# A change to a kernel

A Trainium2 kernel in raw Bass. Each change is traced through the code before it is run; then its result is given, and at the end why.

## The inputs

The reference program's inputs, by name, type and shape:

~~~text
x: float32 [32, 64, 256]
ctx_2048: float32 [32, 64, 256]
L0_xattn_Wh: float32 [2, 128, 128]
L0_xattn_wg_w: float32 [256, 256]
L0_xattn_wo_w: float32 [256, 256]
L0_xattn_gn_gamma: float32 [256]
L0_xattn_gn_beta: float32 [256]
L0_ffn_gate_w: float32 [16, 256]
L0_ffn_w_gate: float32 [16, 176, 256]
L0_ffn_w_up: float32 [16, 176, 256]
L0_ffn_w_down: float32 [16, 256, 176]
L1_ffn_gate_w: float32 [16, 256]
L1_ffn_expert_up_w: float32 [16, 352, 256]
L1_ffn_expert_down_w: float32 [16, 256, 176]
L1_ffn_shared_up_w: float32 [704, 256]
L1_ffn_shared_down_w: float32 [256, 352]
~~~

## The kernel

This version passes the check below. Parts that the changes do not touch are left out, as marked.

~~~python
from contextlib import ExitStack
import numpy as np
import concourse.bass as bass
from concourse import mybir
F32 = mybir.dt.float32
F32R = mybir.dt.float32r
BF16 = mybir.dt.bfloat16
ALU = mybir.AluOpType
ACT = mybir.ActivationFunctionType
AX = mybir.AxisListType.X
P = 128
B, S, D = 32, 64, 256
TOK = B * S
NT = TOK // P
DK = D // P
BLK = 512
NBLK = TOK // BLK
TPB = BLK // P
E = 16
HID = 176
SHARED = 352
EXPERT_SLABS = E * HID // P
NM = (EXPERT_SLABS, -(-(E * HID + SHARED) // P))
ROWS = 16
HALF = P // ROWS
HALF_SLABS = HID // ROWS
TOPK = (6, 4)
GROUPS, TOPG = 4, 2
HEADS, HD = 16, 16
RH = 2
PAIRS = HEADS // 2
HPH = HEADS // DK
SPREAD_ACT = 5
VW = 2 * (HD + 1)
WCOLS = 3 * DK * P
LN_EPS, GN_EPS = 1e-5, 1e-3
MASKED = -10000.0
RAW, UNROLL = 4, 4
PREP_STEPS = 13
STATS_FROM = 9
PREP_FROM = (8, 7)
PIECES = 2
def retention_mixture_layers(nc, x_d, ctxT_d, ctxV_d, wh_d, wg_d, wo_d, gamma_d, beta_d, router_d,
                             w0_d, w1_d, sel_d, identf_d, identb_d, dmask_d, dup_d, head_mask_d,
                             cbig_d, floor_d, out_d):
    w_d = (w0_d, w1_d)
    with ExitStack() as ctx:
        def sb(name, shape, dt=F32):
            return ctx.enter_context(nc.sbuf_tensor(name, shape, dt))
        def sem(name):
            return ctx.enter_context(nc.semaphore(name))
        x = sb("x", [P, NT, D])
        ident = sb("ident", [P, P])
        identb = sb("identb", [P, P], BF16)
        mean_var = sb("mean_var", [P, 4, NT, 2])
        var_eps = sb("var_eps", [P, 4, NT])
        rstd = sb("rstd", [P, 4, NT])
        minus_half = sb("minus_half", [P, NT])
        stats = sb("stats", [P, NT, 6])
        xn = sb("xn", [P, 2, 2, D])
        x_hi = sb("x_hi", [P, 2, DK, BLK], F32R)
        x_lo = sb("x_lo", [P, 2, DK, BLK], F32R)
# ... lines 63 to 72 left out
        def pair_of(at, width):
            return work[:, at:at + 2 * width].rearrange("p (s n) -> p s n", s=2)
        vt, gate, gate_g, gate_b, yn, wy, wyT = (pair_of(2 * D * n, D) for n in range(7))
        sg, sgc, h = (pair_of(2 * BLK * n, BLK) for n in range(3))
# ... lines 77 to 79 left out
        def until_values(width):
            free_at[0] += width
            return val_buf[:, free_at[0] - width:free_at[0]]
        wh = until_values(RH * P).rearrange("p (h n) -> p h n", h=RH)
        wg = until_values(DK * D).rearrange("p (k n) -> p k n", k=DK)
# ... lines 85 to 95 left out
        gn_rstd = sb("gn_rstd", [P, 2])
        head_mask = sb("head_mask", [P, HPH])
        cbig = sb("cbig", [P, BLK], BF16)
        floor = sb("floor", [P, S])
# ... lines 100 to 116 left out
        gmask = sb("gmask", [P, TPB, GROUPS])
        cw = sb("cw", [P, TPB, E])
        cwp = sb("cwp", [P, TPB, P], BF16)
        cwT = sb("cwT", [P, BLK], BF16)
        weights = sb("weights", [P, 2, E // HALF, BLK])
        one = sb("one", [P, BLK])
        w_raw = sb("w_raw", [P, RAW, WCOLS])
        sel = sb("sel", [P, E // HALF, P], BF16)
        w_hi = sb("w_hi", [P, 2, WCOLS], F32R)
        w_lo = sb("w_lo", [P, 2, WCOLS], F32R)
        h_hi = sb("h_hi", [P, 2, BLK], F32R)
        h_lo = sb("h_lo", [P, 2, BLK], F32R)
        psum = ctx.enter_context(nc.psum_tensor("psum", [P, 8, 512], F32))
        bank = [psum[:, i, :] for i in range(8)]
        prep_bank = bank[5]
        def tr_bank(ln, t):
            if ln == 0:
                return bank[t % 2][:, 0:D]
            if ln == 2:
                return bank[0][:, 0:D]
            return bank[0][:, D:2 * D] if (ln, t // TPB) == (3, 0) else prep_bank[:, 0:D]
        def sum_bank(b):
            return psum[:, 6:8, :] if b + 1 < NBLK else psum[:, 2:4, :]
        def logits_at(ln, j):
            at = bank[1] if (ln, j) == (3, 0) else prep_bank
            return at[:, PAIRS * VW:PAIRS * VW + TPB * E].rearrange("p (t e) -> p t e", t=TPB)
        def cwT_at(ln, j):
            if (ln, j) == (3, 0):
                return bank[0].bitcast(BF16)[:, BLK:2 * BLK]
            return prep_bank.bitcast(BF16)[:, 0:BLK]
        x_in = [sem(f"x_in{j}") for j in range(NBLK)]
        ident_in, consts_in, ctx_in, attw_in, vals_in = (sem(n) for n in ("ident_in", "consts_in", "ctx_in", "attw_in", "vals_in"))
        var_ready, rstd_ready, xn_ready, tr_done, tr_evac = (
            [sem(f"{n}{ln}") for ln in range(4)]
            for n in ("var_ready", "rstd_ready", "xn_ready", "tr_done", "tr_evac"))
        memset_done, tr_hi = sem("memset_done"), sem("tr_hi")
        q_done, k_done, q_evac, k_evac, ret_scores, ret_attn, ret_dup, ret_diag = (
            sem(n) for n in ("q_done", "k_done", "q_evac", "k_evac", "ret_scores", "ret_attn", "ret_dup", "ret_diag"))
        v_done, v_evac, g_done, g_relu, gates_ready, o_done, gn_var, gn_ready, wy_ready, wyT_done, wyT_evac, \
            proj_done, x_added = (sem(n) for n in (
                "v_done", "v_evac", "g_done", "g_relu", "gates_ready", "o_done", "gn_var", "gn_ready", "wy_ready",
                "wyT_done", "wyT_evac", "proj_done", "x_added"))
        router_split, logits_done, z_ready, ez_ready, cwp_ready, cwT_done, cwT_evac, weights_done, weights_ready = (
            sem(n) for n in ("router_split", "logits_done", "z_ready", "ez_ready", "cwp_ready", "cwT_done", "cwT_evac",
                             "weights_done", "weights_ready"))
        w_in = [sem(f"w_in{j}") for j in range(RAW)]
        up_hi, down_hi, up_split, down_split, gate_done, up_done, down_done = (
            sem(n) for n in ("up_hi", "down_hi", "up_split", "down_split", "gate_done", "up_done", "down_done"))
        silu_ready, sgc_ready, h_ready, h_hi_ready, h_lo_ready, y_evac, yT_done, y_added = (
            sem(n) for n in ("silu_ready", "sgc_ready", "h_ready", "h_hi_ready", "h_lo_ready", "y_evac",
                             "yT_done", "y_added"))
        keys_act, keys_pool, vals_clear, vals_ready, s_done, s_evac, smax_ready, shifted, probs_ready, pT_done, \
            pT_evac, pv_done, att_added = (sem(n) for n in (
                "keys_act", "keys_pool", "vals_clear", "vals_ready", "s_done", "s_evac", "smax_ready", "shifted",
                "probs_ready", "pT_done", "pT_evac", "pv_done", "att_added"))
        dve_chain, pool_chain, out_done = sem("dve_chain"), sem("pool_chain"), sem("out_done")
        STEPS = NBLK * sum(NM)
        def blocks(layer):
            return [(b, layer * NBLK * NM[0] + b * NM[layer]) for b in range(NBLK)]
        def over_steps(eng, layer, first, step):
            turns = (EXPERT_SLABS - PREP_STEPS - 1) // UNROLL
            peel = EXPERT_SLABS - 1 - turns * UNROLL
            for m in range(peel):
                step(first + m, m, first + m)
            with eng.Fori(0, turns) as turn:
                for u in range(UNROLL):
                    m = turn * UNROLL + (peel + u)
                    step(m + first, m, first + peel + u)
            for m in range(EXPERT_SLABS - 1, NM[layer]):
                step(first + m, m, first + m)
        def piece_of(k):
            n = B // (PIECES * NBLK)
            return slice(n * k, n * (k + 1))
        def keys_of(t, head):
            return keys[:, t % 2, :, :, head], ctxT[:, :, P * t:P * (t + 1)].rearrange("p g (b s) -> p g b s", b=2)
        def preparation(layer, b, m):
            return (2 * layer + 1, b + 1) if isinstance(m, int) and m < PREP_STEPS and b + 1 < NBLK else None
        def at_least(eng, semaphore, value):
            if not isinstance(value, int) or value > 0:
                eng.wait_ge(semaphore, value)
        block = ctx.enter_context(nc.Block())
        @block.sync
        def _(sp):
            sp.dma_start(ident[:], identf_d).then_inc(ident_in, 16)
            for j in range(NBLK):
                sp.dma_start(x[:, TPB * j:TPB * (j + 1), :],
                             x_d[BLK * j:BLK * (j + 1), :].rearrange("(t p) d -> p t d", p=P)).then_inc(x_in[j], 16)
            sp.dma_start(wh, wh_d).then_inc(attw_in, 16)
            sp.dma_start(ctxT[:], ctxT_d).then_inc(ctx_in, 16)
            for dst, src in ((wg, wg_d), (wo, wo_d), (gamma, gamma_d), (beta, beta_d),
                             (dmask, dmask_d), (dup, dup_d)):
                sp.dma_start(dst, src).then_inc(attw_in, 16)
            for dst, src in ((identb[:], identb_d), (sel[:], sel_d), (router[:], router_d), (head_mask[:], head_mask_d), (cbig[:], cbig_d),
                             (floor[:], floor_d)):
                sp.dma_start(dst, src).then_inc(consts_in, 16)
            sp.dma_start(ctxV[:].rearrange("p b i d -> p (b i d)"), ctxV_d).then_inc(vals_in, 16)
            def store(b):
                sp.wait_ge(y_added, NBLK + b + 1)
                sp.dma_start(out_d[BLK * b:BLK * (b + 1), :].rearrange("(t p) d -> p t d", p=P),
                             x[:, TPB * b:TPB * (b + 1), :]).then_inc(out_done, 16)
            def load(n, m, s):
                at_least(sp, down_split, n - (RAW - 1))
                sp.dma_start(w_raw[:, s % RAW, :], w_of[m]).then_inc(w_in[s % RAW], 16)
            for layer in range(2):
                w_of = w_d[layer]
                for b, first in blocks(layer):
                    over_steps(sp, layer, first, load)
                    if layer == 1 and b > 0:
                        store(b - 1)
            store(NBLK - 1)
            sp.wait_ge(out_done, 16 * NBLK)
        @block.gpsimd
        def _(pool):
            count = [0]
            def chain(ins):
                count[0] += 1
                ins.then_inc(pool_chain, 1)
                pool.wait_ge(pool_chain, count[0])
            def norm_scale(ln, j):
                t = slice(TPB * j, TPB * (j + 1))
                pool.wait_ge(var_ready[ln], j + 1)
                chain(pool.tensor_scalar(var_eps[:, ln, t], mean_var[:, ln, t, 1], LN_EPS, None, ALU.add))
                pool.tensor_tensor(rstd[:, ln, t], var_eps[:, ln, t], minus_half[:, t], ALU.pow).then_inc(rstd_ready[ln], 1)
            chain(pool.memset(minus_half[:], -0.5))
            pool.memset(attn_diag, 0.0).then_inc(memset_done, 1)
# ... lines 242 to 250 left out
            for t in range(NT):
                p = t % 2
                if t in (PREP_FROM[0], PREP_FROM[0] + TPB):
                    norm_scale(1, (t - PREP_FROM[0]) // TPB)
                pool.wait_ge(g_relu, t + 1)
                at_least(pool, wy_ready, t - 1)
# ... lines 257 to 262 left out
            def split_up(n, s):
                q, r, up = s % 2, s % RAW, slice(0, 2 * DK * P)
                pool.wait_ge(up_hi, n + 1)
                pool.tensor_tensor(w_lo[:, q, up], w_raw[:, r, up], w_hi[:, q, up], ALU.subtract) \
                    .then_inc(up_split, 1)
            def split_down(n, s):
                q, r, down = s % 2, s % RAW, slice(2 * DK * P, WCOLS)
                pool.wait_ge(down_hi, n + 1)
                pool.tensor_tensor(w_lo[:, q, down], w_raw[:, r, down], w_hi[:, q, down], ALU.subtract) \
                    .then_inc(down_split, 1)
            def values_piece(b, k):
                a, piece = k % 2, PIECES * b + k // 2
                rows, at, seqs = slice(S * a, S * (a + 1)), a * (HD + 1), piece_of(piece)
                pool.wait_ge(vals_clear, piece + 1)
                pool.wait_ge(vals_in, 16)
                pool.tensor_copy(vals[rows, seqs, :, at:at + HD], ctxV[rows, seqs]).then_inc(vals_ready, 1)
                pool.wait_ge(vals_ready, 2 * PIECES * b + k + 1)
            split_up(0, 0)
            for layer in range(2):
                for b, first in blocks(layer):
                    def step(n, m, s):
                        if not (isinstance(n, int) and n == STEPS - 1):
                            split_up(n + 1, s + 1)
                        split_down(n, s)
                        if isinstance(m, int) and m == EXPERT_SLABS - 1 and b + 2 < NBLK:
                            norm_scale(2 * layer + 1, b + 2)
                        if layer == 0 and isinstance(m, int) and 9 <= m < 9 + 2 * PIECES:
                            pool.wait_ge(down_split, n + 1)
                            values_piece(b, m - 9)
                    over_steps(pool, layer, first, step)
                if layer == 0:
                    def spread(t):
                        at_least(pool, s_done, t - 1)
                        for head in range(SPREAD_ACT, HPH):
                            dst, src = keys_of(t, head)
                            mask = head_mask[:, head:head + 1].unsqueeze(2).unsqueeze(3).broadcast_to([P, DK, 2, S])
                            last = pool.tensor_tensor(dst, src, mask, ALU.mult)
                        last.then_inc(keys_pool, 1)
                    norm_scale(2, 0)
                    spread(0)
                    for t in range(NT):
                        if t + 1 < NT:
                            spread(t + 1)
                        if t % TPB == 0 and t // TPB + 1 < NBLK:
                            norm_scale(2, t // TPB + 1)
                        if t in (PREP_FROM[1], PREP_FROM[1] + TPB):
                            norm_scale(3, (t - PREP_FROM[1]) // TPB)
                        pool.wait_ge(smax_ready, t + 1)
                        sc = probs[:, t % 2].rearrange("p (h k) -> p h k", h=HEADS)
# ... lines 312 to 314 left out
        def _(act):
            def high(ln, t):
                act.wait_ge(tr_done[ln], t + 1)
                cols = slice(P * (t % TPB), P * (t % TPB + 1))
                act.copy(x_hi[:, t // TPB % 2, :, cols],
                         tr_bank(ln, t).rearrange("p (k n) -> p k n", k=DK)).then_inc(tr_hi, 1)
            def router_exp(ln, j):
                act.wait_ge(z_ready, NBLK * (ln // 2) + j + 1)
                act.activation(ez[:], z[:], ACT.Exp).then_inc(ez_ready, 1)
            def combine_weights(ln, j):
                act.wait_ge(cwT_done, NBLK * (ln // 2) + j + 1)
                at_least(act, weights_done, NBLK * (ln // 2) + j)
                act.copy(cwT[:], cwT_at(ln, j)).then_inc(cwT_evac, 1)
            def spread_weights(ln, j):
                act.wait_ge(weights_done, NBLK * (ln // 2) + j + 1)
                act.copy(weights[:, j % 2], psum[:, 4:6, :]).then_inc(weights_ready, 1)
            def prepare(ln, j, m):
                if 1 <= m < 1 + TPB:
                    high(ln, TPB * j + m - 1)
                if m == 5:
                    router_exp(ln, j)
                if m == 11:
                    combine_weights(ln, j)
                if m == 12:
                    spread_weights(ln, j)
            def prepare_rest(ln):
                for m in range(11, PREP_STEPS):
                    prepare(ln, 0, m)
            def up_high(n, s):
                q, r, up = s % 2, s % RAW, slice(0, 2 * DK * P)
                act.wait_ge(w_in[r], (n - r) * (16 // RAW) + 16)
                at_least(act, up_done, n - 1)
                act.copy(w_hi[:, q, up], w_raw[:, r, up]).then_inc(up_hi, 1)
            for t in range(NT):
                act.wait_ge(tr_done[0], t + 1)
                act.copy(xT[:, :, P * t:P * (t + 1)],
                         tr_bank(0, t).rearrange("p (k n) -> p k n", k=DK)).then_inc(tr_evac[0], 1)
            for n in range(RH * NBLK):
                hd, j = n // NBLK, n % NBLK
                act.wait_ge(q_done, n + 1)
                act.copy(qT[:, hd, BLK * j:BLK * (j + 1)], bank[2 + n % 2]).then_inc(q_evac, 1)
            for i in range(NT + 3):
                if i < NT:
                    act.wait_ge(v_done, i + 1)
                    at_least(act, o_done, i - 1)
                    act.copy(vt[:, i % 2], bank[3][:, 0:D]).then_inc(v_evac, 1)
                    act.wait_ge(g_done, i + 1)
                    at_least(act, gates_ready, i - 1)
                    act.activation(gate[:, i % 2], bank[2][:, 0:D], ACT.Relu).then_inc(g_relu, 1)
                if i >= 3:
                    j = i - 3
                    act.wait_ge(wyT_done, j + 1)
                    at_least(act, proj_done, j - 1)
                    act.copy(wyT[:, j % 2], bank[4][:, 0:D]).then_inc(wyT_evac, 1)
                if PREP_FROM[0] < i:
                    prepare(1, 0, i - PREP_FROM[0] - 1)
                if i == NT // 2:
                    up_high(0, 0)
            def mixture(layer):
                def sum_to_sbuf(b, through):
                    act.wait_ge(down_done, through)
                    at_least(act, yT_done, NBLK * layer + b)
                    act.copy(ysb, psum[:, 6:8, :]).then_inc(y_evac, 1)
                for b, first in blocks(layer):
                    def step(n, m, s):
                        q, r, down = s % 2, s % RAW, slice(2 * DK * P, WCOLS)
                        if isinstance(m, int) and m == 1 and b > 0:
                            sum_to_sbuf(b - 1, first)
                        if not (isinstance(n, int) and n == STEPS - 1):
                            up_high(n + 1, s + 1)
                        act.wait_ge(gate_done, n + 1)
                        at_least(act, sgc_ready, n - 1)
                        act.activation(sg[:, q], bank[q], ACT.Silu).then_inc(silu_ready, 1)
                        at_least(act, down_done, n - 1)
                        act.copy(w_hi[:, q, down], w_raw[:, r, down]).then_inc(down_hi, 1)
                        if preparation(layer, b, m) and m != 5:
                            prepare(*preparation(layer, b, m), m)
                        act.wait_ge(h_ready, n + 1)
                        act.copy(h_hi[:, q], h[:, q]).then_inc(h_hi_ready, 1)
                        if preparation(layer, b, m) and m == 5:
                            prepare(*preparation(layer, b, m), m)
                    over_steps(act, layer, first, step)
                sum_to_sbuf(NBLK - 1, first + NM[layer])
            prepare_rest(1)
            mixture(0)
            act.wait_ge(yT_done, NBLK)
            def queries(t):
                act.wait_ge(tr_done[2], t + 1)
                at_least(act, s_done, t - 1)
                act.copy(q_t[:, t % 2], tr_bank(2, t).rearrange("p (k n) -> p k n", k=DK)).then_inc(tr_evac[2], 1)
            def spread(t):
                at_least(act, s_done, t - 1)
                for head in range(SPREAD_ACT):
                    dst, src = keys_of(t, head)
                    last = act.activation(dst, src, ACT.Copy, scale=head_mask[:, head:head + 1])
                last.then_inc(keys_act, 1)
            spread(0)
            queries(0)
            for i in range(NT + 2):
                if i >= 2:
                    j = i - 2
                    act.wait_ge(pT_done, j + 1)
                    at_least(act, pv_done, j - 1)
                    act.copy(probsT[:, j % 2], psum[:, 2:4, :].rearrange("p k n -> p (k n)")).then_inc(pT_evac, 1)
                if i + 1 < NT:
                    spread(i + 1)
                    queries(i + 1)
                if 1 <= i <= NT:
                    act.wait_ge(shifted, i)
                    act.activation(probs[:, (i - 1) % 2], probs[:, (i - 1) % 2], ACT.Exp).then_inc(probs_ready, 1)
                if PREP_FROM[1] <= i:
                    prepare(3, 0, i - PREP_FROM[1])
            prepare_rest(3)
            mixture(1)
        @block.vector
        def _(dve):
            count = [0]
            def chain(ins):
                count[0] += 1
                ins.then_inc(dve_chain, 1)
                dve.wait_ge(dve_chain, count[0])
            def norm_stats(ln, j):
                for t in range(TPB * j, TPB * (j + 1)):
                    last = dve.bn_stats(stats[:, t, :], x[:, t, :])
                chain(last)
                for t in range(TPB * j, TPB * (j + 1)):
                    last = dve.bn_aggr(mean_var[:, ln, t, :], stats[:, t, :])
                last.then_inc(var_ready[ln], 1)
            def tile_stats(ln, t):
                chain(dve.bn_stats(stats[:, t, :], x[:, t, :]))
                last = dve.bn_aggr(mean_var[:, ln, t, :], stats[:, t, :])
                if t % TPB == TPB - 1:
                    last.then_inc(var_ready[ln], 1)
            def normalise(ln, t):
                if t % TPB == 0:
                    dve.wait_ge(rstd_ready[ln], t // TPB + 1)
                at_least(dve, tr_done[ln], t - 1)
                dve.tensor_scalar(xn[:, ln % 2, t % 2], x[:, t, :], mean_var[:, ln, t, 0:1], rstd[:, ln, t:t + 1],
                                  ALU.subtract, ALU.mult).then_inc(xn_ready[ln], 1)
            def split_routers():
                chain(dve.tensor_copy(router_hi[:], router[:]))
                dve.tensor_tensor(router_lo[:], router[:], router_hi[:], ALU.subtract).then_inc(router_split, 1)
            def low(ln, t):
                dve.wait_ge(tr_hi, NT * (ln // 2) + t + 1)
                part, cols = t // TPB % 2, slice(P * (t % TPB), P * (t % TPB + 1))
                dve.tensor_tensor(x_lo[:, part, :, cols], tr_bank(ln, t).rearrange("p (k n) -> p k n", k=DK),
                                  x_hi[:, part, :, cols].bitcast(F32), ALU.subtract).then_inc(tr_evac[ln], 1)
            def over(a, n=E):
                return a.unsqueeze(2).broadcast_to([P, TPB, n])
            def router_shift(ln, j):
                dve.wait_ge(logits_done, NBLK * (ln // 2) + j + 1)
                chain(dve.tensor_reduce(zmax[:], logits_at(ln, j), AX, ALU.max))
                dve.tensor_tensor(z[:], logits_at(ln, j), over(zmax[:]), ALU.subtract).then_inc(z_ready, 1)
            scores = cand[:, :, 0:E]
            def router_softmax(ln, j):
                layer = ln // 2
                dve.wait_ge(ez_ready, NBLK * layer + j + 1)
                chain(dve.tensor_reduce(zsum[:], ez[:], AX, ALU.add))
                chain(dve.reciprocal(zrec[:], zsum[:]))
                chain(dve.tensor_tensor(scores, ez[:], over(zrec[:]), ALU.mult))
# ... lines 475 to 490 left out
            def router_choose(ln, j):
                layer = ln // 2
                width = E + 8 - TOPK[layer]
                for t in range(TPB):
                    last = dve.max(top[:, t, :], cand[:, t, 0:width])
                chain(last)
                for t in range(TPB):
                    last = dve.match_replace(left[:, t, 0:width], top[:, t, :], cand[:, t, 0:width], 0.0)
                chain(last)
                chain(dve.tensor_tensor(cw[:], scores, left[:, :, 0:E], ALU.subtract))
            def router_norm(ln, j):
                if ln // 2 == 1:
                    chain(dve.tensor_reduce(zsum[:], cw[:], AX, ALU.add))
                    chain(dve.tensor_scalar(zsum[:], zsum[:], 1e-20, None, ALU.add))
                    chain(dve.reciprocal(zrec[:], zsum[:]))
                    chain(dve.tensor_tensor(cw[:], cw[:], over(zrec[:]), ALU.mult))
            def router_parts(ln, j):
                at_least(dve, cwT_done, NBLK * (ln // 2) + j)
                parts = [cwp[:, :, E * k:E * (k + 1)] for k in range(3)]
                chain(dve.tensor_copy(parts[0], cw[:]))
                chain(dve.tensor_tensor(z[:], cw[:], parts[0], ALU.subtract))
                chain(dve.tensor_copy(parts[1], z[:]))
                dve.tensor_tensor(parts[2], z[:], parts[1], ALU.subtract).then_inc(cwp_ready, 1)
            router_stages = (router_softmax, router_groups, router_choose, router_norm, router_parts)
            def prepare(ln, j, m):
                if 1 <= m < 1 + TPB:
                    low(ln, TPB * j + m - 1)
                if m < TPB:
                    normalise(ln, TPB * j + m)
                if m == 5:
                    router_shift(ln, j)
                for at, stage in enumerate(router_stages):
                    if m == 6 + at:
                        stage(ln, j)
# ... lines 525 to 550 left out
            for i in range(NT + 3):
# ... lines 552 to 557 left out
                    dve.wait_ge(gates_ready, j + 1)
                    at_least(dve, wyT_done, j - 1)
                    chain(dve.tensor_tensor(wy[:, p], yn[:, p], gate_g[:, p], ALU.mult))
                    dve.tensor_tensor(wy[:, p], wy[:, p], gate_b[:, p], ALU.add).then_inc(wy_ready, 1)
                if i < NT:
                    p = i % 2
                    dve.wait_ge(o_done, i + 1)
                    chain(dve.bn_stats(gn_stats[:, p, :], bank[p][:, 0:D]))
                    at_least(dve, gn_ready, i - 1)
                    dve.bn_aggr(gn_mv[:, p, :], gn_stats[:, p, :]).then_inc(gn_var, 1)
                if i >= 3:
                    j = i - 3
                    dve.wait_ge(proj_done, j + 1)
                    dve.tensor_tensor(x[:, j, :], x[:, j, :], bank[6 + j % 2][:, 0:D], ALU.add).then_inc(x_added, 1)
                if PREP_FROM[0] - TPB <= i < PREP_FROM[0] + TPB:
                    dve.wait_ge(x_added, i - 3)
                    tile_stats(1, i - (PREP_FROM[0] - TPB))
                if PREP_FROM[0] <= i:
                    prepare(1, 0, i - PREP_FROM[0])
            def clear_values(piece):
                seqs = piece_of(piece)
                chain(dve.memset(vals[:, seqs], 0.0))
                for a in range(2):
                    rows, at = slice(S * a, S * (a + 1)), a * (HD + 1) + HD
                    last = dve.memset(vals[rows, seqs, :, at:at + 1], 1.0)
                last.then_inc(vals_clear, 1)
            def mixture(layer):
                def weight_of(b, m):
                    if not isinstance(m, int):
                        return weights[:, b % 2, 1]
                    return weights[:, b % 2, m // HALF_SLABS] if m < EXPERT_SLABS else one[:]
                def add_sum(b):
                    dve.wait_ge(yT_done, NBLK * layer + b + 1)
                    xs = x[:, TPB * b:TPB * (b + 1), :].rearrange("p (k t) d -> p k (t d)", k=2)
                    dve.tensor_tensor(xs, xs, sum_bank(b), ALU.add).then_inc(y_added, 1)
                for b, first in blocks(layer):
                    def step(n, m, s):
                        q = s % 2
                        if isinstance(m, int) and m == 1 and b > 0:
                            add_sum(b - 1)
                        dve.wait_ge(silu_ready, n + 1)
                        if isinstance(m, int) and m == 0:
                            dve.wait_ge(weights_ready, NBLK * layer + b + 1)
                        dve.tensor_tensor(sgc[:, q], sg[:, q], weight_of(b, m), ALU.mult).then_inc(sgc_ready, 1)
                        dve.wait_ge(up_done, n + 1)
                        dve.wait_ge(sgc_ready, n + 1)
                        dve.tensor_tensor(h[:, q], sgc[:, q], bank[2 + q], ALU.mult).then_inc(h_ready, 1)
                        if preparation(layer, b, m):
                            prepare(*preparation(layer, b, m), m)
                        if isinstance(m, int) and 0 <= m - STATS_FROM < TPB and b + 2 < NBLK:
                            tile_stats(2 * layer + 1, TPB * (b + 2) + m - STATS_FROM)
                        if layer == 0 and isinstance(m, int) and m in (7, 9):
                            clear_values(PIECES * b + (m - 7) // 2)
                        dve.wait_ge(h_hi_ready, n + 1)
                        at_least(dve, down_done, n - 1)
                        dve.tensor_tensor(h_lo[:, q], h[:, q], h_hi[:, q].bitcast(F32), ALU.subtract) \
                           .then_inc(h_lo_ready, 1)
                    over_steps(dve, layer, first, step)
                if layer == 0:
                    norm_stats(2, 0)
                    for t in range(2):
                        normalise(2, t)
                add_sum(NBLK - 1)
                dve.wait_ge(y_added, NBLK * (layer + 1))
            mixture(0)
            def heads(t):
                return probs[:, t % 2].rearrange("p (h k) -> p h k", h=HEADS)
            for i in range(NT + 2):
                if i < NT:
                    if i % TPB == 0 and i // TPB + 1 < NBLK:
                        norm_stats(2, i // TPB + 1)
                    if i + 2 < NT:
                        normalise(2, i + 2)
                    dve.wait_ge(s_done, i + 1)
                    at_least(dve, pT_done, i - 1)
                    src = psum[:, 4 + 2 * (i % 2):6 + 2 * (i % 2), :].rearrange("p k (h s) -> p (k h) s", s=S)
                    dve.scalar_tensor_tensor(out=heads(i), in0=src, scalar=HD ** -0.5,
                                             in1=floor[:].unsqueeze(1).broadcast_to([P, HEADS, S]),
                                             op0=ALU.mult, op1=ALU.max).then_inc(s_evac, 1)
                    dve.wait_ge(s_evac, i + 1)
                    dve.tensor_reduce(smax[:, i % 2], heads(i), AX, ALU.max).then_inc(smax_ready, 1)
                if i >= 2:
                    j = i - 2
                    dve.wait_ge(pv_done, j + 1)
                    o = bank[1][:, 0:PAIRS * VW].rearrange("p (h w) -> p h w", w=HD + 1)
                    chain(dve.reciprocal(orec[:, j % 2], o[:, :, HD]))
                    chain(dve.tensor_tensor(onorm[:, j % 2].rearrange("p (h d) -> p h d", d=HD), o[:, :, 0:HD],
                                            orec[:, j % 2].unsqueeze(2).broadcast_to([P, HEADS, HD]), ALU.mult))
                    dve.tensor_tensor(x[:, j, :], x[:, j, :], onorm[:, j % 2], ALU.add).then_inc(att_added, 1)
                if PREP_FROM[1] - TPB <= i < PREP_FROM[1] + TPB:
                    dve.wait_ge(att_added, i - 2)
                    tile_stats(3, i - (PREP_FROM[1] - TPB))
                if PREP_FROM[1] <= i:
                    prepare(3, 0, i - PREP_FROM[1])
            dve.wait_ge(att_added, NT)
            mixture(1)
        @block.tensor
        def _(pe):
            def transposes(ln, t):
                pe.wait_ge(xn_ready[ln], t + 1)
                if ln % 2 == 1 and t % TPB == 0:
                    at_least(pe, weights_ready, NBLK * (ln // 2) + t // TPB)
                at_least(pe, tr_evac[ln], t if ln else t - 1)
                for k in range(DK):
                    last = pe.transpose(tr_bank(ln, t)[:, P * k:P * (k + 1)],
                                        xn[:, ln % 2, t % 2, P * k:P * (k + 1)], ident[:])
                last.then_inc(tr_done[ln], 1)
            def three(out, a, b, start, stop):
                pe.matmul(out, a[0], b[0], start=start, stop=False)
                pe.matmul(out, a[0], b[1], start=False, stop=False)
                return pe.matmul(out, a[1], b[0], start=False, stop=stop)
            def logits(ln, t):
                layer, j, i = ln // 2, t // TPB, t % TPB
                pe.wait_ge(tr_evac[ln], t + 1)
                tile = slice(P * i, P * (i + 1))
                for k in range(DK):
                    e = slice((layer * DK + k) * E, (layer * DK + k + 1) * E)
                    last = three(logits_at(ln, j)[:, i, :], (x_hi[:, j % 2, k, tile], x_lo[:, j % 2, k, tile]),
                                 (router_hi[:, e], router_lo[:, e]), k == 0, k == DK - 1)
                if i == TPB - 1:
                    last.then_inc(logits_done, 1)
            def combine_weights(ln, j):
                pe.wait_ge(cwp_ready, NBLK * (ln // 2) + j + 1)
                for t in range(TPB):
                    last = pe.transpose(cwT_at(ln, j)[:, P * t:P * (t + 1)], cwp[:, t, :], identb[:])
                last.then_inc(cwT_done, 1)
            def spread_weights(ln, j):
                pe.wait_ge(cwT_evac, NBLK * (ln // 2) + j + 1)
                for g in range(E // HALF):
                    last = pe.matmul(bank[4 + g], sel[:, g, :], cwT[:], start=True, stop=True)
                last.then_inc(weights_done, 1)
            def prepare(ln, j, m):
                if 2 <= m < 2 + TPB:
                    logits(ln, TPB * j + m - 2)
                if 1 <= m < 1 + TPB:
                    transposes(ln, TPB * j + m - 1)
                if m == 11:
                    combine_weights(ln, j)
                if m == 12:
                    spread_weights(ln, j)
            def prepare_rest(ln, begin):
                for m in range(begin, PREP_STEPS):
                    prepare(ln, 0, m)
            pe.wait_ge(ident_in, 16)
# ... lines 702 to 704 left out
            pe.wait_ge(ctx_in, 16)
            pe.wait_ge(tr_evac[0], NT)
            for n in range(RH * NBLK):
                hd, cols = n // NBLK, slice(BLK * (n % NBLK), BLK * (n % NBLK + 1))
# ... lines 709 to 722 left out
            for i in range(NT + 4):
# ... lines 724 to 732 left out
                if i < NT:
                    p, tile = i % 2, slice(P * i, P * (i + 1))
                    for hd in range(RH):
                        last = pe.matmul(bank[3][:, P * hd:P * (hd + 1)], ctxT[:, hd, tile], wh[:, hd, :],
                                         start=True, stop=True)
                    last.then_inc(v_done, 1)
                    at_least(pe, g_relu, i)
                    for k in range(DK):
                        last = pe.matmul(bank[2][:, 0:D], xT[:, k, tile], wg[:, k, :], start=k == 0,
                                         stop=k == DK - 1)
                    last.then_inc(g_done, 1)
                if 3 <= i < NT + 3:
# ... lines 745 to 747 left out
                    for k in range(DK):
                        last = pe.transpose(bank[4][:, P * k:P * (k + 1)], wy[:, p, P * k:P * (k + 1)], ident[:])
                    last.then_inc(wyT_done, 1)
                if 4 <= i:
                    p = (i - 4) % 2
                    pe.wait_ge(wyT_evac, i - 3)
                    at_least(pe, x_added, i - 5)
                    for k in range(DK):
                        last = pe.matmul(bank[6 + p][:, 0:D], wyT[:, p, P * k:P * (k + 1)], wo[:, k, :],
                                         start=k == 0, stop=k == DK - 1)
                    last.then_inc(proj_done, 1)
                if PREP_FROM[0] < i:
                    prepare(1, 0, i - PREP_FROM[0] - 1)
            def mixture(layer):
                def sum_transposed(b):
                    pe.wait_ge(y_evac, NBLK * layer + b + 1)
                    for t in range(TPB):
                        for k in range(DK):
                            at = D * (t % 2) + P * k
                            last = pe.transpose(sum_bank(b)[:, t // 2, at:at + P], ysb[:, k, P * t:P * (t + 1)], ident[:])
                    last.then_inc(yT_done, 1)
                for b, first in blocks(layer):
                    def up(n, m, s):
                        q, r = s % 2, s % RAW
                        pe.wait_ge(up_split, n + 1)
                        def half(out, base):
                            for k in range(DK):
                                w = slice(base + P * k, base + P * (k + 1))
                                last = three(out, (w_hi[:, q, w], w_lo[:, q, w]),
                                             (x_hi[:, b % 2, k], x_lo[:, b % 2, k]), k == 0, k == DK - 1)
                            return last
                        at_least(pe, silu_ready, n - 1)
                        half(bank[q], 0).then_inc(gate_done, 1)
                        if isinstance(m, int) and m == 1 and b > 0:
                            sum_transposed(b - 1)
                        if preparation(layer, b, m):
                            prepare(*preparation(layer, b, m), m)
                        at_least(pe, h_ready, n - 1)
                        half(bank[2 + q], DK * P).then_inc(up_done, 1)
                    def down(n, s, start, stop):
                        q = s % 2
                        pe.wait_ge(down_split, n + 1)
                        pe.wait_ge(h_lo_ready, n + 1)
                        for k in range(DK):
                            w = slice(2 * DK * P + P * k, 2 * DK * P + P * (k + 1))
                            last = three(bank[6 + k], (w_hi[:, q, w], w_lo[:, q, w]), (h_hi[:, q], h_lo[:, q]),
                                         start, stop)
                        last.then_inc(down_done, 1)
                    def step(n, m, s):
                        up(n, m, s)
                        if isinstance(m, int) and m == 1:
                            at_least(pe, y_added, NBLK * layer + b)
                        if not isinstance(m, int) or m > 0:
                            down(n - 1, s - 1, isinstance(m, int) and m == 1, False)
                        elif b > 0:
                            down(n - 1, s - 1, False, True)
                    over_steps(pe, layer, first, step)
                down(first + NM[layer] - 1, first + NM[layer] - 1, False, True)
                sum_transposed(NBLK - 1)
            prepare_rest(1, PREP_STEPS - 2)
            mixture(0)
            transposes(2, 0)
            for i in range(NT + 2):
                if i < NT:
                    p = i % 2
                    pe.wait_ge(keys_act, i + 1)
                    pe.wait_ge(keys_pool, i + 1)
                    pe.wait_ge(tr_evac[2], i + 1)
                    at_least(pe, s_evac, i - 1)
                    for g in range(DK):
                        out = bank[4 + 2 * p + g]
                        pe.matmul(out, identb[:], cbig[:], start=True, stop=False, skip_group_check=True)
                        for b in range(2):
                            q = slice(S * b, S * (b + 1))
                            last = pe.matmul(out[q], q_t[:, p, g, q],
                                             keys[:, p, g, b].rearrange("p h s -> p (h s)"), start=False, stop=True,
                                             skip_group_check=True)
                    last.then_inc(s_done, 1)
                at_least(pe, tr_evac[3], min(i - PREP_FROM[1] - 1, TPB))
                if i + 1 < NT:
                    transposes(2, i + 1)
                if 2 <= i - PREP_FROM[1] < 2 + TPB:
                    pe.wait_ge(att_added, i - 2)
                    logits(3, i - PREP_FROM[1] - 2)
                if i >= 2:
                    j = i - 2
                    p = j % 2
                    pe.wait_ge(vals_ready, 2 * PIECES * NBLK)
                    pe.wait_ge(pT_evac, j + 1)
                    at_least(pe, att_added, j)
                    if i > PREP_FROM[1] + 5:
                        pe.wait_ge(z_ready, NBLK + 1)
                    for b in range(2):
# ... lines 841 to 844 left out
                    last.then_inc(pv_done, 1)
                if 1 <= i - PREP_FROM[1] < 1 + TPB:
                    pe.wait_ge(tr_evac[2], min(i + 2, NT))
                    transposes(3, i - PREP_FROM[1] - 1)
                if 1 <= i <= NT:
                    j = i - 1
# ... lines 851 to 853 left out
                    for n in range(PAIRS):
                        last = pe.transpose(bank[2 + n // 4][:, P * (n % 4):P * (n % 4 + 1)],
                                            probs[:, p, P * n:P * (n + 1)], ident[:])
                    last.then_inc(pT_done, 1)
            prepare_rest(3, PREP_STEPS - 2)
            mixture(1)
def masks():
# ... lines 861 to 868 left out
    chan = np.arange(P)
    head_mask = np.stack([(chan // HD == h) for h in range(HPH)], 1).astype(f)
    sel = np.zeros((P, E // HALF, P), f)
    for k in range(3):
# ... lines 873 to 875 left out
    masked = np.tile(masked, (2, HPH))
    return {
        "identf": np.eye(P, dtype=f), "identb": np.eye(P, dtype=f), "dmask": dmask, "dup": np.hstack([eye, eye]),
        "head_mask": head_mask, "sel": sel, "cbig": np.where(masked, f(-2.0 ** 100), f(0.0)).astype(f),
        "floor": np.where(masked[:, 0:S], f(MASKED), f(-3.4e38)).astype(f),
    }
def by_slab(w):
    return w.reshape(E // HALF, HALF, HALF_SLABS, ROWS, D).transpose(0, 2, 1, 3, 4).reshape(E * HID, D)
def slabs(gate, up, down):
    n = gate.shape[0] // P
    parts = [w.reshape(n, P, DK, P).transpose(0, 3, 2, 1).reshape(n, P, DK * P) for w in (gate, up)]
    return np.ascontiguousarray(np.concatenate(parts + [down.reshape(n, P, D)], 2))
def kernel(**inputs):
    import concourse.bacc as bacc
# ... lines 890 to 920 left out
    aps = [nc.dram_tensor(k, v.shape, mybir.dt.from_np(v.dtype), kind="ExternalInput").ap()
           for k, v in arrays.items()]
    out = nc.dram_tensor("out", (TOK, D), F32, kind="ExternalOutput").ap()
# ... lines 924 to 927 left out
~~~

## The check

Each version is built for the chip and then run in the instruction-level simulator with its race detector on. The run must end, and the outputs must be finite and agree with the reference within bounds. A version can fail by a data race, a semaphore race, a deadlock, NaN or inf, wrong values, a read of memory that it has not written, or a refusal by the build. The simulator fills memory that was never written with NaN and refuses most reads of bytes that still belong to an earlier tile. The race detector takes semaphore waits and drains, with what follows from them, as order. Queue order serves between TensorE's matmuls and transposes, except in the row-tile case below; on another engine it does not order a compute instruction's write after an earlier compute instruction's read, whatever the distance. It also counts as data races, when nothing orders them, two engines on one PSUM bank and 32-partition quadrant, reads included; two matmuls from different row tiles of one tiling mode into one bank and quadrant; and two Pool instructions in which different Q7 cores both read or both write the same 16 partitions, the cores being counted from each operand's start partition. A wait on an engine's compute instruction covers its earlier compute instructions. Most reads of SBUF or PSUM bytes last written under another tensor's name are refused, padding included.

## Change 1, to the kernel above

~~~diff
--- before.py
+++ after.py
@@ -38,7 +38,7 @@
 RAW, UNROLL = 4, 4
 PREP_STEPS = 13
 STATS_FROM = 9
-PREP_FROM = (8, 7)
+PREP_FROM = (7, 6)
 PIECES = 2
 def retention_mixture_layers(nc, x_d, ctxT_d, ctxV_d, wh_d, wg_d, wo_d, gamma_d, beta_d, router_d,
                              w0_d, w1_d, sel_d, identf_d, identb_d, dmask_d, dup_d, head_mask_d,
@@ -370,6 +370,12 @@
                     prepare(1, 0, i - PREP_FROM[0] - 1)
                 if i == NT // 2:
                     up_high(0, 0)
+            def spread(t):
+                at_least(act, s_done, t - 1)
+                for head in range(SPREAD_ACT):
+                    dst, src = keys_of(t, head)
+                    last = act.activation(dst, src, ACT.Copy, scale=head_mask[:, head:head + 1])
+                last.then_inc(keys_act, 1)
             def mixture(layer):
                 def sum_to_sbuf(b, through):
                     act.wait_ge(down_done, through)
@@ -394,21 +400,15 @@
                         if preparation(layer, b, m) and m == 5:
                             prepare(*preparation(layer, b, m), m)
                     over_steps(act, layer, first, step)
+                if layer == 0:
+                    spread(0)
                 sum_to_sbuf(NBLK - 1, first + NM[layer])
             prepare_rest(1)
             mixture(0)
-            act.wait_ge(yT_done, NBLK)
             def queries(t):
                 act.wait_ge(tr_done[2], t + 1)
                 at_least(act, s_done, t - 1)
                 act.copy(q_t[:, t % 2], tr_bank(2, t).rearrange("p (k n) -> p k n", k=DK)).then_inc(tr_evac[2], 1)
-            def spread(t):
-                at_least(act, s_done, t - 1)
-                for head in range(SPREAD_ACT):
-                    dst, src = keys_of(t, head)
-                    last = act.activation(dst, src, ACT.Copy, scale=head_mask[:, head:head + 1])
-                last.then_inc(keys_act, 1)
-            spread(0)
             queries(0)
             for i in range(NT + 2):
                 if i >= 2:
@@ -570,8 +570,9 @@
                     dve.wait_ge(proj_done, j + 1)
                     dve.tensor_tensor(x[:, j, :], x[:, j, :], bank[6 + j % 2][:, 0:D], ALU.add).then_inc(x_added, 1)
                 if PREP_FROM[0] - TPB <= i < PREP_FROM[0] + TPB:
-                    dve.wait_ge(x_added, i - 3)
-                    tile_stats(1, i - (PREP_FROM[0] - TPB))
+                    tile = i - (PREP_FROM[0] - TPB)
+                    dve.wait_ge(x_added, tile + 1)
+                    tile_stats(1, tile)
                 if PREP_FROM[0] <= i:
                     prepare(1, 0, i - PREP_FROM[0])
             def clear_values(piece):
@@ -645,8 +646,9 @@
                                             orec[:, j % 2].unsqueeze(2).broadcast_to([P, HEADS, HD]), ALU.mult))
                     dve.tensor_tensor(x[:, j, :], x[:, j, :], onorm[:, j % 2], ALU.add).then_inc(att_added, 1)
                 if PREP_FROM[1] - TPB <= i < PREP_FROM[1] + TPB:
-                    dve.wait_ge(att_added, i - 2)
-                    tile_stats(3, i - (PREP_FROM[1] - TPB))
+                    tile = i - (PREP_FROM[1] - TPB)
+                    dve.wait_ge(att_added, tile + 1)
+                    tile_stats(3, tile)
                 if PREP_FROM[1] <= i:
                     prepare(3, 0, i - PREP_FROM[1])
             dve.wait_ge(att_added, NT)
~~~

### Trace

**Step 1. The hunks in order.**
- `PREP_FROM = (7, 6)`: both preparation windows start one trip earlier. It touches the Vector, Scalar, Tensor and Pool loops of both attention phases, bank 5 (`prep_bank`), and banks 0 and 1 for `(3, 0)`. Semaphores, among others: `tr_done`, `tr_hi`, `logits_done`, `cwp_ready`, `cwT_done`, `cwT_evac`, `rstd_ready`.
- `spread` on the Scalar engine is defined before `mixture`; its body is the same. It writes `keys` and increments `keys_act`.
- `spread(0)` is issued inside `mixture(0)` before the last `sum_to_sbuf`. `act.wait_ge(yT_done, NBLK)` is removed.
- Vector statistics of ln 1: the wait becomes `x_added >= tile + 1`.
- Vector statistics of ln 3: the wait becomes `att_added >= tile + 1`.

**Step 2. Statistics waits, ln 1.** The window is `3 <= i < 11`. At i=3, tile=0 and the wait is `x_added >= 1`; the add for j=0 was issued just above in the same trip. At i=6, tile=3 and the wait is 4. At i=10, tile=7 and the wait is 8. The old form `i - 3` gave 1 at i=4 for tile 0, so it carried slack; the new form is exact. Each tile's `x` is added before its statistics, and the wait on `x_added` closes this.

**Step 3. Statistics waits, ln 3.** The window is `2 <= i < 10`. At i=2, tile=0 and the wait is `att_added >= 1`, with j=0 added just above. At i=9, tile=7 and the wait is 8, with j=7. This is exact again.

**Step 4. Can the earlier norm scale deadlock?** Pool at t=7 runs `norm_scale(1, 0)`, which waits for `var_ready[1] >= 1`. The Vector engine gives that at i=6, tile 3, which needs `x_added >= 4`, hence `proj_done >= 4`, hence the Tensor engine's trip 7. The earlier Pool trips supply the gates for that. At t=11 Pool needs `var_ready[1] >= 2`, from Vector i=10. In the second phase Pool at t=6 needs `var_ready[3] >= 1` from Vector i=5. By then Pool has issued `spread(7)`, which precedes `norm_scale` in trip 6. No cycle appears in the printed lines.

**Step 5. Trip counts of preparation in the first attention phase.**
- Vector: `range(NT + 3)`, i=7..18, `prepare(1, 0, i - 7)` gives m=0..11. The last stage is `router_parts` at m=10, i=17. Nothing happens at m=11.
- Scalar: `range(NT + 3)`, i=8..18, `prepare(1, 0, i - 8)` gives m=0..10. Then `prepare_rest(1)` gives m=11 and 12. Each stage runs once.
- Tensor: `for i in range(NT + 4)`, i=8..19, `prepare(1, 0, i - PREP_FROM[0] - 1)` gives m=0..11. With the old value 8 it gave i=9..19, m=0..10.

Then the Tensor engine runs `prepare_rest(1, PREP_STEPS - 2)`, that is `for m in range(11, 13)`: m=11 and m=12. Does m=11 now run twice? The line `if m == 11: combine_weights(ln, j)` has no guard, and the `prepare_rest` call is not in the diff. So `combine_weights(1, 0)` is issued at i=19 and again right after the loop.

**Step 6. What the second copy does.** The body waits `cwp_ready >= NBLK * 0 + 0 + 1 = 1`, already met for the first copy. It then runs four transposes into `cwT_at(1, 0)`, which is `prep_bank.bitcast(BF16)[:, 0:BLK]` in bank 5, and increments `cwT_done` to 2.

The reader is Scalar `combine_weights(1, 0)` in `prepare_rest(1)`: `act.wait_ge(cwT_done, 1)`, then `act.copy(cwT[:], cwT_at(ln, j))`, which reads bank 5 and increments `cwT_evac`. The first copy's increment satisfies that wait.

Is there any wait on the Tensor engine between the first copy and the second that covers the Scalar read? After the i=19 `prepare`, the trip ends; the next call is `prepare_rest(1, 11)`, whose m=11 body has only `cwp_ready`. The wait on `cwT_evac >= 1` stands in `spread_weights` at m=12, after the second transposes. In the other direction, the Scalar engine waits for 1, not for 2. Nothing orders the Scalar read of bank 5 against the second write of the same bytes. All 128 partitions of bank 5 are involved, so every quadrant is shared. The Trainium skill's PSUM page says a Tensor write and a Scalar read of one bank and quadrant must be kept apart by a semaphore, and that the hardware does not arbitrate.

The values written are identical, since `cwp` has not changed. That does not help: the conflict is in the accesses, and it exists on every schedule because no ordering path exists.

**Step 7. Later effects of the extra increment.** `cwT_done` runs one ahead: 2 after block 0. For block 1, Scalar waits `cwT_done >= 2`, already met before that block's transposes, so it can read bank 5 early. Vector `router_parts(1, 1)` waits for 1 only. These can give further races or stale weights, but they come after step 6.

**Step 8. The second attention phase.** Tensor issues explicit transposes and logits there, and `prepare_rest(3, 11)` runs m=11 once. Scalar: `range(NT + 2)`, i=6..17, `prepare(3, 0, i - 6)` gives m=0..11, so Scalar `combine_weights(3, 0)` runs at i=17 and again in `prepare_rest(3)`. It waits for `cwT_done >= 5`, which the surplus has already made true by the end of `mixture(0)`. The copy can precede the Tensor write. A second duplicate, also later.

**Step 9. The moved spread and the removed wait.** `queries(0)` still waits for `tr_done[2] >= 1`, and Tensor `transposes(2, 0)` follows `sum_transposed(NBLK - 1)`, so that wait covers `yT_done` for `q_t`. `spread(0)` now precedes it and writes `keys[:, 0]`. Where `keys` and `ysb` are placed is in left-out kernel lines, so an overlap cannot be decided.

**Step 10. Weighing.** The statistics waits hold and no deadlock shows. The earliest certain fault is the doubled `combine_weights(1, 0)` on the Tensor engine: its second write to bank 5 is unordered with the Scalar copy, before `mixture(0)` starts. The surplus on `cwT_done` and the Scalar duplicate follow. The forecast is a data race report on PSUM bank 5.

Verdict before the run: it fails with a data race (chance of passing: 3 in 100).

### Result

The version failed with a data race.

~~~text
PsumBankConflict: PSUM bank conflict (core 0): Activation READ(psum) and the earlier PE WRITE(psum) both use PSUM bank 5, partitions 0-31, and nothing orders them: the earlier instruction is PE instruction #313 and engine Activation is only synchronized with PE instructions through #309.
Prior Instruction I-7357 :  PE Matmult out=[dt.bfloat16@psum_set+5504:[[8192, 128], [1, 128]]] in=[dt.bfloat16@identb_set:[[128, 128], [1, 128]], dt.bfloat16@cwp_set+384:[[512, 128], [1, 128]]] start_tensor_calc=True stop_tensor_calc=True is_transpose=True tile_size=(128, 128) tile_position=(0, 0)  update:S[cwT_done]++1
Current Instruction I-2074 : ACT TensorCopy wait:S[cwT_done]>=1 out=[dt.bfloat16@cwT_set:[[512, 128], [1, 512]]] in=[dt.bfloat16@psum_set+5120:[[8192, 128], [1, 512]]]  update:S[cwT_evac]++1
~~~

## Trying a fix

Steps 5 and 6 found it: PE #313 is the last transpose of the doubled `combine_weights(1, 0)`, while Activation is ordered only through #309 by `cwT_done >= 1`. The repair issues m=11 once on Tensor, and once on Scalar for `(3, 0)`, the slip of step 8.

~~~diff
--- before.py
+++ after.py
@@ -339,5 +339,5 @@
                     spread_weights(ln, j)
             def prepare_rest(ln):
-                for m in range(11, PREP_STEPS):
+                for m in range(11 + ln // 2, PREP_STEPS):
                     prepare(ln, 0, m)
             def up_high(n, s):
@@ -807,5 +807,5 @@
                 down(first + NM[layer] - 1, first + NM[layer] - 1, False, True)
                 sum_transposed(NBLK - 1)
-            prepare_rest(1, PREP_STEPS - 2)
+            prepare_rest(1, PREP_STEPS - 1)
             mixture(0)
             transposes(2, 0)
~~~

Tensor then runs m=11 at i=19 and only m=12 after the loop, so `cwT_done` counts one per block again. Scalar runs m=11 for ln 3 at i=17, after its last `pT_evac`, so Tensor can still reach its transposes. The other windows keep their relative trips. The main risk is the early `spread(0)`: if the left-out placement of `keys` overlaps `h`, a second race appears. Pool's own early spread makes an overlap with `ysb` unlikely. Chance of passing: 77 in 100.

The patched version failed with a data race.

~~~text
PsumBankConflict: PSUM bank conflict (core 0): PE WRITE(psum) and the earlier DVE READ(psum) both use PSUM bank 1, partitions 0-31, and nothing orders them: the earlier instruction is DVE instruction #774 and engine PE is only synchronized with DVE instructions through #772. Two engines may not access one 2048-byte PSUM bank within the same 32-partition quadrant at the same time, reads included and whether or not their bytes overlap (here partitions 0-127 on DVE and 0-127 on PE): the bank is one single-ported RAM per partition and the hardware does not arbitrate. On trn2 the NEFF runs to completion and NRT reports TRAINIUM_NC_ERROR_TYPE_PSUM_COLLISION (NRT_EXEC_COMPLETED_WITH_ERR, code 1004), a colliding read can return corrupted data and a colliding Activation or DVE write is mostly dropped; measured for every pairing of a PE write, an Activation read or write and a DVE read or write in one block, clean across quadrants and across banks. Order the two with a semaphore wait, or put them on different banks. (neuron-cc's scheduler fences such pairs, in a pass concourse does not run; Ti
~~~

### A second try, on top of the first

The bank 5 conflict is gone; another one that it hid now shows. The message, cut at its end, says that a PE write to bank 1 is ordered through DVE #772 only, while DVE #774 reads that bank. The numbers fit the end of the second attention phase: #772 is likely the `cwp_ready` instruction of `router_parts(3, 0)`, #773 the reciprocal and #774 the product reading `o` for j=15. With `PREP_FROM[1]` at 7, m=10 fell in trip 17, after those reads. With 6 it falls in trip 16, before them. Tensor then waits for `cwp_ready`, and `mixture(1)` writes bank 1 with its odd gate. Tensor needs `att_added >= NT`. Put before `mixture(1)`, the wait also reaches Scalar through `gate_done`, should `sg` share bytes with `onorm`.

~~~diff
--- before.py
+++ after.py
@@ -859,4 +859,5 @@
                     last.then_inc(pT_done, 1)
             prepare_rest(3, PREP_STEPS - 2)
+            pe.wait_ge(att_added, NT)
             mixture(1)
 def masks():
~~~

`att_added` reaches 16 in Vector trip 17, whose add follows both bank 1 reads and needs only `pv_done` from Tensor's finished trip 17, so no cycle forms. In the first phase `wy_ready` 16 already covers the reads of banks 0 and 1, and `h_lo_ready` those of 6 and 7. What remains open is the early `spread(0)` and the left-out placement of `keys`; the run passed that point to reach this message, which speaks for it if the detector follows the simulated order. Chance of passing: 85 in 100.

The patched version passed the check.

The run confirms that no reported race or deadlock remains; nothing was run on a chip. The patch cures both faults, but holds even m=0 of `mixture(1)`, whose gate writes bank 0; that possible overlap is given up. The first forecast's "keep their relative trips" is false: `router_parts(3, 0)` passed ahead of trip 17's reads. The bytes of `sg`, `onorm`, `keys` and `ysb`, and the `wy_ready` cover, were guesses at left-out lines. No run tested the Scalar edit alone.

## Why change 1 failed

The deciding rule for both races is that two engines on one PSUM bank and quadrant need order; it stands in the check, the messages and the Trainium skill's PSUM page.

At bank 5 the protection was the pair of `PREP_FROM[0]` at 8 and a remainder beginning at 11: the loop stopped at m=10.

At bank 1 it was the place of one stage. A wait on a compute instruction covers the earlier compute instructions of its engine, not the later ones. With `PREP_FROM[1]` at 7, `router_parts(3, 0)` closed Vector trip 17, so its `cwp_ready` carried the last reads of `o` as well. With 6 it closes trip 16. Nothing later in `prepare_rest(3, PREP_STEPS - 2)` brings those reads back, and `half(bank[q], 0)` at m=1 writes their bank.

A chip can be harmed too: accesses that overlap in time raise `PSUM_COLLISION` and readers mostly get wrong data, even where the rewritten values are identical.

The trace in hindsight. The forecast was right; steps 5 and 6 decided it. Step 2 is false in "so it carried slack": with 8, tile is i-4 and `i - 3` equals tile+1, already exact. Step 8's Scalar duplicate is real by count (i=17 gives m=11, then `prepare_rest(3)`), though no run showed it alone; the patched version lacks it, and step 7's surplus too. Step 9 rested on left-out lines; the patched version keeps that move and passes.

The trace missed the second race, on bank 1, which the first try's run showed: it never compared the Vector stage m=10 with the last attention reads in trip 17. The first forecast missed it as well. The patched version supplies the order with `pe.wait_ge(att_added, NT)`.

To carry over. When a constant shifts a software-pipelined stage window, recount on every engine which stages the loop now reaches and where the unchanged remainder call begins, then recheck each access that was ordered only because a stage, for whose semaphore another engine waits, came after it on the same engine.
